# A change to a kernel

A Trainium2 kernel in raw Bass. Each change is traced through the code before it is run; then its result is given, and at the end why.

## The inputs

From the reference program:

~~~python
kernel_name = 'mk_recurrent_d1_jaxref_r2_c3c93b'
_drawn_inputs = setup_inputs
def setup_inputs(seed: int=0):
    np.random.seed(seed)
    _w = jnp.asarray
    def _L0_attn_setup():
        import jax, jax.numpy as jnp
        import numpy as np
        B, S, D, O = (8, 1024, 512, 512)
        key = jax.random.key(seed)
        k_in, k_a, k_bc = jax.random.split(key, 3)
        inputs = jax.random.normal(k_in, (B, S, D), dtype=jnp.float32)
        A = jax.random.uniform(k_a, (D,), minval=-0.99, maxval=0.99, dtype=jnp.float32)
        BC = jax.random.normal(k_bc, (D, O), dtype=jnp.float32) / D
        return {'inputs': inputs, 'A': A, 'BC': BC}
    _L0_attn_in = _L0_attn_setup()
    def _L0_ffn_setup():
        import jax, jax.numpy as jnp
        import numpy as np
        B, S, H, E = (2, 4096, 512, 8)
        SCALE = 0.5
        key = jax.random.key(seed)
        k1, k2 = jax.random.split(key)
        x = jax.random.normal(k1, (B, S, H), dtype=jnp.float32)
        gate_w = jax.random.normal(k2, (E, H), dtype=jnp.float32) * 0.02
        coeff = SCALE * (1.0 + 0.05 * jnp.arange(E, dtype=jnp.float32))
        expert_w = coeff[:, None, None] * jnp.eye(H, dtype=jnp.float32)
        return {'x': x, 'gate_w': gate_w, 'expert_w': expert_w}
    _L0_ffn_in = _L0_ffn_setup()
    _d = {'L0_attn_inputs': _L0_attn_in['inputs'], 'L0_attn_A': _L0_attn_in['A'], 'L0_attn_BC': _L0_attn_in['BC'], 'L0_ffn_gate_w': _L0_ffn_in['gate_w'], 'L0_ffn_expert_w': _L0_ffn_in['expert_w']}
    _x0 = _d['L0_attn_inputs']
    _d['L0_attn_inputs'] = jax.random.normal(jax.random.fold_in(jax.random.key(seed), 1), (4, 2048, 512), dtype=_x0.dtype)
    del _x0
    return _d
def setup_inputs(seed=0):
    import zlib
    import numpy as np
    out = dict(_drawn_inputs(seed))
    spreads = {}
    factors = {}
    for name, (base, spread) in spreads.items():
        noise = np.random.default_rng([zlib.crc32(name.encode()), seed]).standard_normal(out[name].shape)
        drawn = base * np.exp(spread * noise) if base else spread * noise
        out[name] = jnp.asarray(drawn.astype(out[name].dtype))
    for name, factor in factors.items():
        out[name] = (out[name] * factor).astype(out[name].dtype)
    return out
~~~

## The kernel

This version passes the check below. Parts that the changes do not touch are left out, as marked.

~~~python
from contextlib import ExitStack
import numpy as np
import concourse.bass as bass
from concourse import mybir
ALU = mybir.AluOpType
ACT = mybir.ActivationFunctionType
AX = mybir.AxisListType
F32 = mybir.dt.float32
F32R = mybir.dt.float32r
BF16 = mybir.dt.bfloat16
I32 = mybir.dt.int32
P = 128
EPS = 1e-5
def bass_recurrent_routed(nc, x_in, a_in, bc_in, gate_in, expert_in, out):
    BATCH, SEQ, D = x_in.shape
    E = gate_in.shape[0]
    O = bc_in.shape[1]
    TOKENS = BATCH * SEQ
    CH = D // P
    TPG = 2
    GT = TPG * P
    GROUPS = TOKENS // GT
    GPB = SEQ // GT
    BLOCKS = E * CH
    TILES = TOKENS // P + E - 1
    XR = 4
    WR = 2
    RR = 6
    OR = 3
    LOOPS = TILES // RR - 1
    PAD = 16
    ROW = D + O + PAD
    LINE = 16
    COLS = P // CH
    TROWS = E * TOKENS // P + 8
    FILL = 256
    NEW = GT // P
    PLANNED = -(-TILES // 16) * 16
    LATE = 1
    FIRST = 4
    SIDE = 2
    Q = 32
    LAST = (GROUPS - 1) % 2
    EMPTY = TOKENS
    assert D == O and BLOCKS == GROUPS and CH == 4 and WR == 2 and GPB % 4 == 0 and GROUPS % 4 == 0
    rows = nc.dram_tensor("token_rows", (TOKENS, ROW), F32).ap()
    table = nc.dram_tensor("slot_table", (TROWS, P * LINE), I32).ap()
# ... lines 48 to 54 left out
    out_flat = out.rearrange("b s d -> (b s) d")
    w_e = expert_in.rearrange("e (f i r) (j q) -> e f j r i q", i=CH, r=Q, q=P)
    with ExitStack() as ctx:
        def sb(name, shape, dt):
            return ctx.enter_context(nc.sbuf_tensor(name, shape, dt))
        def sem(name):
            return ctx.enter_context(nc.semaphore(name))
# ... lines 62 to 66 left out
        a_col = sb("a_col", [P, CH], F32)
        split = sb("split", [P, 2, 2, CH * GT], F32R)
        xnt = sb("xnt", [P, CH, GT], F32)
        SIZES = {"x": XR * TPG * D, "hs": 2 * CH * GT, "s": 2 * TPG * (O + PAD), "w": WR * D}
        work = sb("work", [P, sum(SIZES.values())], F32)
        at = dict(zip(SIZES, np.cumsum([0, *SIZES.values()]).tolist()))
        def part(start, *shape):
            flat = work[:, start:start + int(np.prod(shape))]
            names = "abcd"[:len(shape)]
            if len(shape) == 1:
                return flat
            return flat.rearrange(f"p ({' '.join(names)}) -> p {' '.join(names)}", **dict(zip(names, shape)))
        x_sb = part(at["x"], XR, TPG, D)
        hs = part(at["hs"], 2, CH, GT)
# ... lines 81 to 88 left out
        o_sb = part(RR * ROW + 2 * D, OR, O)
        plan_at = RR * ROW + 2 * D + OR * O
        slot_tok = part(plan_at, TILES).bitcast(I32)
        assert plan_at >= at["w"] and plan_at + TILES <= sum(SIZES.values())
        blk_i = part(FIRST * ROW, P * LINE).bitcast(I32).rearrange("p (q w) -> p q w", w=LINE)
        assert FIRST * ROW >= 2 * TPG * D
        plan = xnt[:, :, :].rearrange("p c n -> p (c n)")
        sums_at = P + TILES * (E + 1)
        blk_f = plan[:, 0:P]
        past = plan[0:1, P:P + TILES * E].rearrange("p (j e) -> p j e", e=E)
        e_row_f = plan[0:1, P + TILES * E:sums_at]
        def sums(i, n=1):
            return plan[:, sums_at + i * E:sums_at + (i + n) * E]
        tile_i = sums(0, 2).rearrange("p (i e) -> p i e", i=2).bitcast(I32)
# ... lines 103 to 107 left out
        done2_n = sums(6 + FIRST, FIRST).rearrange("p (j e) -> p j e", j=FIRST)
        pick2 = sums(6 + 2 * FIRST, FIRST).rearrange("p (j i) -> p i j", j=FIRST)
        slot2 = sums(6 + 3 * FIRST, 1)[:, 0:FIRST].bitcast(I32)
        ids2_at = sums_at + (7 + 3 * FIRST) * E
        ids2 = plan[:, ids2_at:ids2_at + FIRST * LINE].bitcast(I32).rearrange("p (j w) -> p j w", w=LINE)
        assert ids2_at + FIRST * LINE <= CH * GT and FIRST <= E
        x2_hi = [split[:, v, 0, 0:D] for v in range(2)]
        x2_lo = [split[:, v, 1, 0:D] for v in range(2)]
        ident = sb("ident", [P, P], F32)
        before = sb("before", [P, P], BF16)
# ... lines 118 to 120 left out
        e_row = sb("e_row", [1, TILES], I32)
        score_sb = sb("score_sb", [P, GT], F32)
        score = sb("score", [P, TPG, E], F32)
# ... lines 124 to 135 left out
        top = sb("top", [P, TPG], F32)
        ranked = sb("ranked", [P, TPG, E], F32)
        first = sb("first", [P, TPG], F32)
        onehot = sb("onehot", [P, 2, TPG, E], BF16)
# ... lines 140 to 143 left out
        j_row = sb("j_row", [1, TILES], F32)
        j_first = sb("j_first", [P, FIRST], F32)
        slot_first = sb("slot_first", [P, FIRST], F32)
        pick = sb("pick", [P, 4], F32)
        blk_row = sb("blk_row", [P, 1], I32)
        def bank(name, n=1):
            return ctx.enter_context(nc.psum_tensor(name, [P, n, 512], F32))
        ps_xt = bank("ps_xt", 2)
# ... lines 152 to 155 left out
        USED = (CH - 1) * COLS + E
# ... lines 157 to 161 left out
        bank_score = ps_gate[:, 0, P + USED + E:P + USED + E + TPG * E].rearrange("p (t e) -> p t e", t=TPG)
        part_ps = ps_gate[:, 0, TPG * P:TPG * P + GT]
        slot_ps = ps_gate[:, 0, TPG * P:TPG * P + P]
# ... lines 165 to 183 left out
        blk_loaded = sem("blk_loaded")
# ... lines 185 to 208 left out
        lo_done = sem("lo_done")
# ... lines 210 to 216 left out
        gate_step = sem("gate_step")
# ... lines 218 to 223 left out
        wt_done = sem("wt_done")
# ... lines 225 to 230 left out
        blk_f_ready = sem("blk_f_ready")
        slot_turned = sem("slot_turned")
        slot_tok_ready = sem("slot_tok_ready")
        xn2_ready = sem("xn2_ready")
        x2_done = sem("x2_done")
        x2_hi_done = sem("x2_hi_done")
        x2_lo_done = sem("x2_lo_done")
        z_done = sem("z_done")
        silu_done = sem("silu_done")
        prod_done = sem("prod_done")
        o_ready = sem("o_ready")
        block = ctx.enter_context(nc.Block())
        def rounds(U, it, c, ring):
            return (U // ring) * it + c // ring
        def wait(engine, semaphore, count):
            if not (isinstance(count, int) and count <= 0):
                engine.wait_ge(semaphore, count)
        def block_of(whole, e, c):
            f = c % CH
            return whole[:, bass.ds(CH * (e + c // CH), CH), f * P:(f + 1) * P]
        @block.sync
        def _(sp):
            def load_x(it, c):
                nc.sync.dma_start(x_sb[:, c % XR], x_g[4 * it + c]).then_inc(x_loaded[c % XR], 16)
            def next_x(it, c):
                sp.wait_ge(xt_done, 4 * it + c + 1)
                load_x(it, c + XR)
            def copy_x(it, c):
                nc.sync.dma_start(rows_g[4 * it + c][:, :, 0:D], x_g[4 * it + c]).then_inc(x_copied, 16)
            def store_x(it, c):
                sp.wait_ge(x_loaded[c % XR], 16 * (rounds(4, it, c, XR) + 1))
                nc.sync.dma_start(rows_g[4 * it + c][:, :, 0:D], x_sb[:, c % XR]).then_inc(x_stored[c % XR], 16)
            def store_s(it, c):
                sp.wait_ge(s_taken, TPG * (4 * it + c + 1))
                sp.wait_ge(mv_taken, 4 * it + c + 1)
                nc.sync.dma_start(rows_g[4 * it + c][:, :, D:D + O + PAD], s_out[:, c % 2]).then_inc(s_stored[c % 2], 16)
            def empty(it, c):
                wait(sp, table_empty[c % 2], 16 * rounds(4, it, c, 2))
                nc.sync.dma_start(table_g[4 * it + c], empty_ids[0:NEW * P * LINE // FILL].unsqueeze(1).to_broadcast(
                    [NEW * P * LINE // FILL, E, FILL])).then_inc(table_empty[c % 2], 16)
            def load_w(it, c):
                wait(sp, wt_done, 4 * it + c - WR + 1)
                for j in range(CH):
                    nc.sync.dma_start(w_stage[Q * j:Q * (j + 1), c % WR].rearrange("r (i q) -> r i q", i=CH),
                                      w_e[it + c // CH, c % CH, j]).then_inc(w_loaded[c % WR], 16)
# ... lines 276 to 314 left out
        def _(pool):
# ... lines 316 to 344 left out
            def add_identity(it, c):
                f = Q * (c % CH)
                w = w_stage[:, c % WR, 0:Q]
                diagonal = bass.AP(w.tensor, w.offset, [w.ap[0], (P + Q, CH), (1, Q)])
                pool.wait_ge(w_loaded[c % WR], 16 * CH * (rounds(4, it, c, WR) + 1))
                nc.gpsimd.tensor_tensor(diagonal, diagonal, ident[:, f:f + Q].unsqueeze(1).to_broadcast([P, CH, Q]),
                                        ALU.add).then_inc(w_ready, 1)
            def count(it, c):
                pool.wait_ge(onehot_ready, 4 * it + c + 1)
                wait(pool, rank_done, 4 * it + c)
                wait(pool, seen_ready, 4 * it + c)
                nc.gpsimd.tensor_tensor(seen[:, (c + 1) % 2], seen[:, c % 2], onehot[:, c % 2],
                                        ALU.add).then_inc(seen_ready, 1)
            def low_part(it, c):
                pool.wait_ge(hi_done, 4 * it + c + 1)
                wait(pool, s_done, TPG * (4 * it + c - 1))
                nc.gpsimd.tensor_tensor(hs_lo[c % 2], hs[:, c % 2], hs_hi[c % 2],
                                        ALU.subtract).then_inc(lo_done, 1)
            def ids_of(u):
                return token_id[:, u].rearrange("p t w -> p (t w)")
            def next_ids(it, c):
                v = c % 2
                wait(pool, id_stored[v], 32 * rounds(4, it, c, 2))
                nc.gpsimd.tensor_tensor(ids_of(v), ids_of(v), id_step[:, 0:1].to_broadcast([P, TPG * LINE]),
                                        ALU.add).then_inc(id_ready, 1)
            def scatter_ids(it, c):
                u = c % 4
                pool.wait_ge(table_empty[c % 2], 16 * (rounds(4, it, c, 2) + 1))
                pool.wait_ge(id_ready, 4 * it + c + 1)
                pool.wait_ge(slot_ready, 4 * it + c + 1)
                for t in range(TPG):
                    nc.gpsimd.indirect_dma_start(
                        out=table_flat, out_offset=bass.IndirectOffsetOnAxis(ap=slot_id[:, u, t:t + 1], axis=0),
                        in_=token_id[:, c % 2, t], in_offset=None,
                        bounds_check=E * TOKENS - 1, oob_is_err=False).then_inc(id_stored[c % 2], 16)
            pool.wait_ge(bc_loaded, 16)
            nc.gpsimd.tensor_copy(bc_hi[:, SIDE:], bc_raw[:, SIDE:]).then_inc(bc_last_hi, 1)
            low_part(0, 0)
            pool.wait_ge(bc_lo_done, 2)
            nc.gpsimd.memset(s_out[:, :, :, O + 2:], 0.0).then_inc(pad_ready, 1)
            next_ids(0, 0)
            add_identity(0, 0)
            def group(it, c, left=2):
                count(it, c)
                if left >= 1:
                    low_part(it, c + 1)
                    next_ids(it, c + 1)
                scatter_ids(it, c)
                if left >= 1:
                    add_identity(it, c + 1)
# ... lines 395 to 402 left out
            for v in range(2):
                pool.wait_ge(id_stored[v], 32 * (GROUPS // 2))
            def first_ids(j):
                pool.wait_ge(slot2_ready, 1)
                nc.gpsimd.indirect_dma_start(
                    out=ids2[:, j], out_offset=None, in_=table_flat,
                    in_offset=bass.IndirectOffsetOnAxis(ap=slot2[:, j:j + 1], axis=0),
                    bounds_check=TROWS * P - 1, oob_is_err=False).then_inc(ids2_loaded[j], 16)
            def all_ids():
                pool.wait_ge(blk_row_ready, 1)
                pool.wait_ge(lo_done, GROUPS)
                pool.wait_ge(end_empty, 16)
                nc.gpsimd.indirect_dma_start(
                    out=blk_i[0:PLANNED].rearrange("p q w -> p (q w)"), out_offset=None, in_=table,
                    in_offset=bass.IndirectOffsetOnAxis(ap=blk_row[0:PLANNED, 0:1], axis=0),
                    bounds_check=TROWS - 1, oob_is_err=False).then_inc(blk_loaded, 16)
            def gather(it, c):
                u = c % RR
                n = RR * it + c
                pool.wait_ge(x_copied, 16 * (XR - 1))
                for v in range(XR):
                    pool.wait_ge(x_stored[v], 16 * (GROUPS // XR - (1 if v < XR - 1 else 0)))
                if n < FIRST:
                    pool.wait_ge(ids2_loaded[n], 16)
                    tok = ids2[:, n, 0:1]
                else:
                    pool.wait_ge(slot_tok_ready, 1)
                    wait(pool, o_ready, n - RR + 1)
                    tok = slot_tok[:, n:n + 1]
                nc.gpsimd.indirect_dma_start(
                    out=row_sb[:, u], out_offset=None, in_=rows,
                    in_offset=bass.IndirectOffsetOnAxis(ap=tok, axis=0),
                    bounds_check=TOKENS - 1, oob_is_err=False).then_inc(row_loaded[u], 16)
            def scatter(it, c):
                u = c % OR
                n = RR * it + c
                pool.wait_ge(slot_tok_ready, 1)
                pool.wait_ge(o_ready, n + 1)
                nc.gpsimd.indirect_dma_start(
                    out=out_flat, out_offset=bass.IndirectOffsetOnAxis(ap=slot_tok[:, n:n + 1], axis=0),
                    in_=o_sb[:, u], in_offset=None,
                    bounds_check=TOKENS - 1, oob_is_err=False).then_inc(out_stored[u], 16)
            first_ids(0)
            first_ids(1)
            for v in range(2):
                pool.wait_ge(s_stored[v], 16 * (GROUPS // 2 + (TPG - 1 if v == LAST else 0)))
            gather(0, 0)
            first_ids(2)
            all_ids()
            gather(0, 1)
            gather(0, 2)
            first_ids(3)
            for c in range(3, RR):
                gather(0, c)
            for c in range(TILES):
                scatter(0, c)
                if c + RR < TILES:
                    gather(0, c + RR)
            for u in range(OR):
                pool.wait_ge(out_stored[u], 16 * len(range(u, TILES, OR)))
        @block.scalar
        def _(act):
            def root(it, c):
                act.wait_ge(var_ready, 4 * it + c + 1)
                wait(act, shift_ready, 4 * it + c)
                nc.scalar.activation(std2[:, :], mv[:, c % 4, :, 1], ACT.Sqrt, bias=eps_col[:, 0:1],
                                     scale=4.0).then_inc(std_ready, 1)
            def normalise(it, c, t):
                if t == 0:
                    wait(act, x_stored[c % XR], 16 * (rounds(4, it, c, XR) - (1 if c % XR < XR - 1 else 0) + 1))
                    act.wait_ge(shift_ready, 4 * it + c + 1)
                xt = x_sb[:, c % XR, t]
                nc.scalar.activation(xt, xt, ACT.Identity, bias=shift[:, c % 2, t:t + 1],
                                     scale=mv[:, c % 4, t, 1:2]).then_inc(xn_ready, 1)
            def copy_tail(it, c):
                act.wait_ge(xt_done, 4 * it + c + 1)
                wait(act, part_done, 4 * it + c)
                nc.scalar.copy(xnt[:, CH // 2:], xt_ps[:, CH // 2:]).then_inc(xnt_tail, 1)
            def copy_head(it, c):
                act.wait_ge(scan_done, CH * (4 * it + c) + CH // 2)
                nc.scalar.copy(xnt[:, :CH // 2], xt_ps[:, :CH // 2]).then_inc(xnt_head, 1)
            def copy_parts(it, c):
                act.wait_ge(part_done, 4 * it + c + 1)
                wait(act, score_done, 4 * it + c)
                nc.scalar.copy(score_sb[:, :], part_ps).then_inc(part_copied, 1)
            def high_part(it, c):
                act.wait_ge(scan_done, CH * (4 * it + c + 1))
                wait(act, s_done, TPG * (4 * it + c - 1))
                nc.scalar.copy(hs_hi[c % 2], hs[:, c % 2]).then_inc(hi_done, 1)
            def block_high(it, c):
                act.wait_ge(wt_done, 4 * it + c + 1)
                nc.scalar.copy(block_of(w_hi, it, c), w_turned).then_inc(w_hi_done, 1)
            def take_s(it, c):
                v = c % 2
                wait(act, s_stored[v], 16 * rounds(4, it, c, 2))
                nc.scalar.copy(s_out[:, v, :, O:O + 2], mv[:, c % 4]).then_inc(mv_taken, 1)
                for t in range(TPG):
                    act.wait_ge(s_done, TPG * (4 * it + c) + t + 1)
                    nc.scalar.copy(s_out[:, v, t, 0:O], ps_s[:, 2 * v + t, :]).then_inc(s_taken, 1)
# ... lines 502 to 518 left out
            def group(it, c, left=3, start=False):
                if not start:
                    block_high(0, c - 1)
                if left >= 1:
                    copy_tail(it, c + 1)
                    copy_head(it, c + 1)
                if not start:
                    take_s(it, c - 1)
                if start:
                    copy_parts(0, 1)
                if left >= 1:
                    high_part(it, c + 1)
                if left >= 2:
                    normalise(it, c + 2, 0)
                if left >= 1 and not start:
                    copy_parts(it, c + 1)
                if left >= 2:
                    normalise(it, c + 2, 1)
                if left >= 3:
                    root(it, c + 3)
# ... lines 539 to 545 left out
            def high_x2(it, c):
                act.wait_ge(x2_done, RR * it + c + 1)
                wait(act, z_done, RR * it + c - 1)
                nc.scalar.copy(x2_hi[c % 2], x2_ps[c % 2]).then_inc(x2_hi_done, 1)
            def silu(it, c):
                act.wait_ge(z_done, RR * it + c + 1)
                wait(act, prod_done, RR * it + c - 1)
                nc.scalar.activation(g_ps[c % 2], z_ps[c % 2], ACT.Silu).then_inc(silu_done, 1)
            high_x2(0, 0)
            high_x2(0, 1)
# ... lines 556 to 560 left out
        def _(dve):
            U = GPB
            def statistics(it, c, start=False):
                if start:
                    dve.wait_ge(x_first, 16)
                else:
                    dve.wait_ge(x_loaded[c % XR], 16 * (rounds(U, it, c, XR) + 1))
                for t in range(TPG):
                    if start and t == 1:
                        dve.wait_ge(x_loaded[0], 16)
                    last = nc.vector.bn_stats(stats[:, t, :], x_sb[:, c % XR, t])
                last.then_inc(stats_done, 1)
            def variance(it, c):
                for t in range(TPG):
                    last = nc.vector.bn_aggr(mv[:, c % 4, t], stats[:, t, :])
                last.then_inc(var_ready, 1)
            def scan(it, c):
                n = U * it + c
                v = c % 2
                dve.wait_ge(xt_done, n + 1)
                wait(dve, lo_done, n - 1)
                wait(dve, scan_done, CH * n)
                for k in range(CH):
                    if k == CH // 2:
                        dve.wait_ge(xnt_tail, n + 1)
                    start = 0.0 if c % GPB == 0 else hs[:, 1 - v, k, GT - 1:GT]
                    nc.vector.tensor_tensor_scan(hs[:, v, k, :], a_col[:, k:k + 1].to_broadcast([P, GT]),
                                                 xt_ps[:, k, :], start, ALU.mult, ALU.add).then_inc(scan_done, 1)
            def deviation(it, c, step):
                n = U * it + c
                m = mv[:, c % 4]
                if step == 0:
                    dve.wait_ge(std_ready, n + 1)
                    nc.vector.reciprocal(half[:, :], std2[:, :]).then_inc(dev_step, 1)
                elif step == 1:
                    dve.wait_ge(dev_step, 4 * n + 1)
                    nc.vector.scalar_tensor_tensor(half[:, :], m[:, :, 1], EPS, half[:, :], ALU.add,
                                                   ALU.mult).then_inc(dev_step, 1)
                elif step == 2:
                    dve.wait_ge(dev_step, 4 * n + 2)
                    nc.vector.scalar_tensor_tensor(std[:, :], std2[:, :], 0.25, half[:, :], ALU.mult,
                                                   ALU.add).then_inc(dev_step, 1)
                elif step == 3:
                    dve.wait_ge(dev_step, 4 * n + 3)
                    nc.vector.reciprocal(m[:, :, 1], std[:, :]).then_inc(dev_step, 1)
                else:
                    dve.wait_ge(dev_step, 4 * n + 4)
                    wait(dve, xn_ready, TPG * (n - 1))
                    nc.vector.scalar_tensor_tensor(shift[:, c % 2], m[:, :, 0], -1.0, m[:, :, 1], ALU.mult,
                                                   ALU.mult).then_inc(shift_ready, 1)
            def place(it, c, step):
                n = U * it + c
                u = c % 4
                if step == 0:
                    dve.wait_ge(rank_done, n + 1)
                    nc.vector.tensor_tensor(placed[:, :, :], rank_ps, onehot[:, c % 2], ALU.mult).then_inc(gate_step, 1)
                else:
                    dve.wait_ge(gate_step, 5 * n + 5)
                    wait(dve, id_stored[c % 2], 32 * (rounds(U, it, c, 2) - 1))
                    with nc.allow_low_precision(reason="one whole number below 2**24 and zeros: the sum is exact"):
                        nc.vector.tensor_reduce(slot_id[:, u], placed[:, :, :], AX.X, ALU.add).then_inc(slot_ready, 1)
            def route(it, c, ahead, behind=True):
                n = U * it + c
                v = c % 2
                if ahead:
                    deviation(it, c + 2, 0)
                dve.wait_ge(score_done, n + 1)
                if behind:
                    place(it, c - 1, 0)
                points = bank_score if n < 3 or n == GROUPS - 1 else score
                nc.vector.tensor_reduce(points[:, :, :], score_ps.rearrange("p t k e -> p t e k"), AX.X,
                                        ALU.add).then_inc(gate_step, 1)
                if behind:
                    place(it, c - 1, 1)
                dve.wait_ge(gate_step, 5 * n + 1)
                nc.vector.tensor_reduce(top[:, :], points[:, :, :], AX.X, ALU.max).then_inc(gate_step, 1)
                if ahead:
                    deviation(it, c + 2, 1)
                dve.wait_ge(gate_step, 5 * n + 2)
                for t in range(TPG):
                    last = nc.vector.scalar_tensor_tensor(ranked[:, t], points[:, t], top[:, t:t + 1],
                                                          prio[:, t], ALU.is_equal, ALU.mult)
                last.then_inc(gate_step, 1)
                if ahead:
                    deviation(it, c + 2, 2)
                dve.wait_ge(gate_step, 5 * n + 3)
                nc.vector.tensor_reduce(first[:, :], ranked[:, :, :], AX.X, ALU.max).then_inc(gate_step, 1)
                if ahead:
                    deviation(it, c + 2, 3)
                dve.wait_ge(gate_step, 5 * n + 4)
                wait(dve, rank_done, n - 1)
                wait(dve, seen_ready, n - 1)
                for t in range(TPG):
                    last = nc.vector.tensor_scalar(onehot[:, v, t], ranked[:, t], first[:, t:t + 1], None,
                                                   ALU.is_equal)
                last.then_inc(onehot_ready, 1)
                if ahead:
                    deviation(it, c + 2, 4)
            def turn_w(c):
                dve.wait_ge(w_ready, c + 1)
                wait(dve, w_lo_done, c)
                nc.vector.transpose(w_blocks, w_stage[:, c % WR].rearrange("p (i k r) -> p i k r", i=CH, r=Q)
                                    ).then_inc(wt_done, 1)
            def block_low(it, c):
                n = U * it + c
                dve.wait_ge(w_hi_done, n + 1)
                nc.vector.tensor_tensor(block_of(w_lo, U // CH * it, c), w_turned, block_of(w_hi, U // CH * it, c),
                                        ALU.subtract).then_inc(w_lo_done, 1)
# ... lines 669 to 689 left out
            route(0, 0, False, behind=False)
            def group(it, c, left=3, start=False):
                if left >= 1:
                    scan(it, c + 1)
                if left == 1:
                    place(it, c, 0)
                    place(it, c, 1)
                if left == 0:
                    place(it, c, 0)
                    nc.vector.tensor_scalar(tile_i[:, 0], count_ps, float(P - 1), None, ALU.add).then_inc(plan_step, 1)
                    place(it, c, 1)
                if not start and left >= 1:
                    block_low(0, c - 1)
                if start:
                    for step in range(5):
                        deviation(0, 2, step)
                if left >= 3:
                    statistics(it, c + 3)
                    dve.wait_ge(stats_done, U * it + c + 4)
                    wait(dve, mv_taken, U * it + c)
                    dve.sem_inc(mv_free, 1)
                    variance(it, c + 3)
                if left >= 1:
                    turn_w(c)
                    route(it, c + 1, left >= 3, behind=left > 1)
            for c in range(GROUPS):
                group(0, c, left=GROUPS - 1 - c, start=(c == 0))
            def step(ins, k):
                ins.then_inc(plan_step, 1)
                dve.wait_ge(plan_step, k)
# ... lines 720 to 749 left out
            block_low(0, GROUPS - 1)
            def normalise(it, c):
                row = row_sb[:, c % RR]
                dve.wait_ge(row_loaded[c % RR], 16 * (rounds(RR, it, c, RR) + 1))
                wait(dve, x2_done, RR * it + c - 1)
                nc.vector.tensor_scalar(xn2[:, c % 2].rearrange("p (k j q) -> p j k q", k=CH, q=Q),
                                        row[:, 0:D].rearrange("p (j k q) -> p j k q", k=CH, q=Q),
                                        row[:, D + O:D + O + 1], row[:, D + O + 1:D + O + 2],
                                        ALU.subtract, ALU.mult).then_inc(xn2_ready, 1)
            def low_x2(it, c):
                dve.wait_ge(x2_hi_done, RR * it + c + 1)
                nc.vector.tensor_tensor(x2_lo[c % 2], x2_ps[c % 2], x2_hi[c % 2],
                                        ALU.subtract).then_inc(x2_lo_done, 1)
            def product(it, c):
                dve.wait_ge(silu_done, RR * it + c + 1)
                wait(dve, out_stored[c % OR], 16 * rounds(RR, it, c, OR))
                nc.vector.tensor_tensor(o_sb[:, c % OR], row_sb[:, c % RR, D:D + O], g_ps[c % 2],
                                        ALU.mult).then_inc(prod_done, 1)
            def residual(it, c):
                dve.wait_ge(prod_done, RR * it + c + 1)
                nc.vector.tensor_tensor(o_sb[:, c % OR], o_sb[:, c % OR], row_sb[:, c % RR, 0:D],
                                        ALU.add).then_inc(o_ready, 1)
            def tile(it, c, ahead=3):
                if ahead >= 3:
                    normalise(it, c + 3)
                if ahead >= 2:
                    low_x2(it, c + 2)
                product(it, c)
                residual(it, c)
            normalise(0, 0)
            low_x2(0, 0)
            dve.wait_ge(blk_loaded, 16)
            nc.vector.tensor_copy(blk_f[0:PLANNED], blk_i[0:PLANNED, :, 0]).then_inc(blk_f_ready, 1)
            normalise(0, 1)
            dve.wait_ge(slot_turned, 1)
            nc.vector.tensor_copy(slot_tok[:, :], slot_ps[:, 0:TILES]).then_inc(slot_tok_ready, 1)
            low_x2(0, 1)
            normalise(0, 2)
            for c in range(TILES):
                tile(0, c, ahead=TILES - 1 - c)
        @block.tensor
        def _(pe):
            pe.wait_ge(const_ready, 17)
            def turn_x(it, c):
                wait(pe, scan_done, CH * (4 * it + c))
                wait(pe, xnt_head, 4 * it + c)
                for t in range(TPG):
                    pe.wait_ge(xn_ready, TPG * (4 * it + c) + t + 1)
                    for k in range(CH):
                        last = nc.tensor.transpose(xt_ps[:, k, t * P:(t + 1) * P],
                                                   x_sb[:, c % XR, t, k * P:(k + 1) * P], ident[:, :])
                last.then_inc(xt_done, 1)
            def score_parts(it, c, placed=False):
                pe.wait_ge(xnt_tail, 4 * it + c + 1)
                pe.wait_ge(xnt_head, 4 * it + c + 1)
                wait(pe, slot_ready, 4 * it + c - (0 if placed else 1))
                wait(pe, onehot_ready, 4 * it + c)
                for k in range(CH):
                    last = nc.tensor.matmul(part_ps[k * COLS:(k + 1) * COLS], gate_col[:, k], xnt[:, k],
                                            start=True, stop=True)
                last.then_inc(part_done, 1)
            def scores(it, c):
                pe.wait_ge(part_copied, 4 * it + c + 1)
                for t in range(TPG):
                    last = nc.tensor.transpose(turned_ps[:, t, 0:USED], score_sb[0:USED, t * P:(t + 1) * P],
                                               ident[0:USED, 0:USED])
                last.then_inc(score_done, 1)
            def ranks(it, c, counted=False):
                pe.wait_ge(onehot_ready, 4 * it + c + 1)
                wait(pe, seen_ready, 4 * it + c)
                wait(pe, slot_ready, 4 * it + c)
                nc.tensor.matmul(rank_ps, ones[:, :], e_base[:, :, :], start=True, stop=False)
                for i in range(TPG):
# ... lines 823 to 835 left out
            def product_hi(it, c, t, first=False):
                v = c % 2
                if t == 0:
                    pe.wait_ge(hi_done, 4 * it + c + 1)
                    wait(pe, s_taken, TPG * (4 * it + c - 1))
                for k in range(CH):
                    if first and t == 0 and k % SIDE == 0:
                        pe.wait_ge(bc_lo_done, k // SIDE + 1)
                    left = hs_hi[v][:, k, t * P:(t + 1) * P]
                    nc.tensor.matmul(ps_s[:, 2 * v + t], left, bc_hi[:, k], start=(k == 0), stop=False)
                    nc.tensor.matmul(ps_s[:, 2 * v + t], left, bc_lo[:, k], start=False, stop=False)
            def product_lo(it, c, t):
                v = c % 2
                pe.wait_ge(lo_done, 4 * it + c + 1)
                for k in range(CH):
                    last = nc.tensor.matmul(ps_s[:, 2 * v + t], hs_lo[v][:, k, t * P:(t + 1) * P], bc_hi[:, k],
                                            start=False, stop=(k == CH - 1))
                last.then_inc(s_done, 1)
            def keep_warm(idle_bank, times):
                for _ in range(times):
                    nc.tensor.transpose(idle_bank[:, 0:P], ident[:, :], ident[:, :])
# ... lines 857 to 867 left out
            def group(it, c, first=False):
                if first:
                    product_hi(it, c, 0, first=(c == 0))
                    turn_x(it, c + 1)
                    product_hi(it, c, 1)
                    product_lo(it, c, 0)
                    score_parts(it, c + 1)
                else:
                    turn_x(it, c + 1)
                    product_hi(it, c, 0)
                    product_hi(it, c, 1)
                    score_parts(it, c + 1)
                    product_lo(it, c, 0)
                product_lo(it, c, 1)
                scores(it, c + 1)
                ranks(it, c)
# ... lines 884 to 902 left out
            product_lo(0, GROUPS - 1, 1)
            def stay_busy(times):
                for _ in range(times):
                    nc.tensor.matmul(x2_ps[1], w_hi[:, 0, 0:P], w_hi[:, 0], start=True, stop=True)
            stay_busy(18)
            pe.wait_ge(ids2_loaded[0], 16)
            stay_busy(17)
            def turn_x2(it, c):
                v = c % 2
                pe.wait_ge(xn2_ready, RR * it + c + 1)
                wait(pe, x2_lo_done, RR * it + c - 1)
                for k in range(CH):
                    last = nc.tensor.transpose(x2_ps[v][:, k * P:(k + 1) * P], xn2[:, v, k * P:(k + 1) * P],
                                               ident[:, :])
                last.then_inc(x2_done, 1)
            def turn_slots():
                pe.wait_ge(blk_f_ready, 1)
                nc.tensor.transpose(slot_ps[:, 0:PLANNED], blk_f[0:PLANNED],
                                    ident[0:PLANNED, 0:PLANNED]).then_inc(slot_turned, 1)
            def expert(it, c, e):
                v = c % 2
                pe.wait_ge(x2_lo_done, RR * it + c + 1)
                wait(pe, silu_done, RR * it + c - 1)
                for k in range(CH):
                    hi, lo = x2_hi[v][:, k * P:(k + 1) * P], x2_lo[v][:, k * P:(k + 1) * P]
                    wh, wl = w_hi[:, e * CH + k], w_lo[:, e * CH + k]
                    nc.tensor.matmul(z_ps[v], hi, wh, start=(k == 0), stop=False)
                    nc.tensor.matmul(z_ps[v], hi, wl, start=False, stop=False)
                    last = nc.tensor.matmul(z_ps[v], lo, wh, start=False, stop=(k == CH - 1))
                    if isinstance(it, int) and it + c == 0 and k == CH - 2:
                        turn_slots()
                last.then_inc(z_done, 1)
            def tile(it, c, ahead=True):
                e = nc.tensor.value_load(e_row[0:1, bass.ds(RR * it + c, 1)], min_val=0, max_val=E - 1)
                if ahead:
                    turn_x2(it, c + 1)
                expert(it, c, e)
            pe.wait_ge(e_row_ready, 1)
            pe.wait_ge(w_lo_done, BLOCKS)
            turn_x2(0, 0)
            stay_busy(6)
            tile(0, 0, ahead=False)
            turn_x2(0, 1)
            for c in range(1, RR):
                tile(0, c)
            with pe.Fori(1, LOOPS) as it:
                for c in range(RR):
                    tile(it, c)
            for c in range(RR * LOOPS, TILES):
                tile(0, c, ahead=c + 1 < TILES)
_INS = ["L0_attn_inputs", "L0_attn_A", "L0_attn_BC", "L0_ffn_gate_w", "L0_ffn_expert_w"]
def kernel(**inputs):
    import numpy as _np
    import concourse.bacc as _bacc
    from concourse import mybir as _mybir
    from concourse.bass_utils import run_bass_kernel_spmd as _run
    nc = _bacc.Bacc("TRN2", target_bir_lowering=False, num_devices=1)
    arrays, args = {}, []
    for name in _INS:
        a = _np.ascontiguousarray(inputs[name])
        arrays[f"in_{name}_dram"] = a
        args.append(nc.dram_tensor(f"in_{name}_dram", a.shape, _mybir.dt.from_np(a.dtype), kind="ExternalInput").ap())
    shape = inputs["L0_attn_inputs"].shape
    out = nc.dram_tensor("out_0_dram", shape, _mybir.dt.float32, kind="ExternalOutput").ap()
    bass_recurrent_routed(nc, *args, out)
    r = _run(nc, [arrays], core_ids=[0])
    return r.results[0]["out_0_dram"]
~~~

## The check

Each version is built for the chip and then run in the instruction-level simulator with its race detector on. The run must end, and the outputs must be finite and agree with the reference within bounds. A version can fail by a data race, a semaphore race, a deadlock, NaN or inf, wrong values, a read of memory that it has not written, or a refusal by the build. The simulator fills memory that was never written with NaN and refuses most reads of bytes that still belong to an earlier tile. The race detector takes semaphore waits and drains, with what follows from them, as order. Queue order serves between TensorE's matmuls and transposes, except in the row-tile case below; on another engine it does not order a compute instruction's write after an earlier compute instruction's read, whatever the distance. It also counts as data races, when nothing orders them, two engines on one PSUM bank and 32-partition quadrant, reads included; two matmuls from different row tiles of one tiling mode into one bank and quadrant; and two Pool instructions in which different Q7 cores both read or both write the same 16 partitions, the cores being counted from each operand's start partition. A wait on an engine's compute instruction covers its earlier compute instructions. Most reads of SBUF or PSUM bytes last written under another tensor's name are refused, padding included.

## Change 1, to the kernel above

~~~diff
--- before.py
+++ after.py
@@ -25,19 +25,19 @@
     TILES = TOKENS // P + E - 1
     XR = 4
     WR = 2
-    RR = 6
+    RR = 5
     OR = 3
-    LOOPS = TILES // RR - 1
     PAD = 16
     ROW = D + O + PAD
     LINE = 16
     COLS = P // CH
     TROWS = E * TOKENS // P + 8
-    FILL = 256
+    FILL = 128
     NEW = GT // P
     PLANNED = -(-TILES // 16) * 16
     LATE = 1
-    FIRST = 4
+    FIRST = 6
+    TURN = 6
     SIDE = 2
     Q = 32
     LAST = (GROUPS - 1) % 2
@@ -67,7 +67,7 @@
         a_col = sb("a_col", [P, CH], F32)
         split = sb("split", [P, 2, 2, CH * GT], F32R)
         xnt = sb("xnt", [P, CH, GT], F32)
-        SIZES = {"x": XR * TPG * D, "hs": 2 * CH * GT, "s": 2 * TPG * (O + PAD), "w": WR * D}
+        SIZES = {"x": XR * TPG * D, "hs": 2 * CH * GT, "s": 2 * TPG * (O + PAD), "w": WR * D, "end": 608}
         work = sb("work", [P, sum(SIZES.values())], F32)
         at = dict(zip(SIZES, np.cumsum([0, *SIZES.values()]).tolist()))
         def part(start, *shape):
@@ -89,9 +89,9 @@
         o_sb = part(RR * ROW + 2 * D, OR, O)
         plan_at = RR * ROW + 2 * D + OR * O
         slot_tok = part(plan_at, TILES).bitcast(I32)
-        assert plan_at >= at["w"] and plan_at + TILES <= sum(SIZES.values())
-        blk_i = part(FIRST * ROW, P * LINE).bitcast(I32).rearrange("p (q w) -> p q w", w=LINE)
-        assert FIRST * ROW >= 2 * TPG * D
+        assert plan_at >= at["s"] and plan_at + TILES + P * LINE <= sum(SIZES.values())
+        blk_i = part(sum(SIZES.values()) - P * LINE, P * LINE).bitcast(I32).rearrange("p (q w) -> p q w", w=LINE)
+        assert FIRST >= RR
         plan = xnt[:, :, :].rearrange("p c n -> p (c n)")
         sums_at = P + TILES * (E + 1)
         blk_f = plan[:, 0:P]
@@ -108,9 +108,10 @@
         done2_n = sums(6 + FIRST, FIRST).rearrange("p (j e) -> p j e", j=FIRST)
         pick2 = sums(6 + 2 * FIRST, FIRST).rearrange("p (j i) -> p i j", j=FIRST)
         slot2 = sums(6 + 3 * FIRST, 1)[:, 0:FIRST].bitcast(I32)
-        ids2_at = sums_at + (7 + 3 * FIRST) * E
-        ids2 = plan[:, ids2_at:ids2_at + FIRST * LINE].bitcast(I32).rearrange("p (j w) -> p j w", w=LINE)
-        assert ids2_at + FIRST * LINE <= CH * GT and FIRST <= E
+        pick = sums(7 + 3 * FIRST)[:, 0:4]
+        blk_row = sums(7 + 3 * FIRST)[:, 4:5].bitcast(I32)
+        assert sums_at + (8 + 3 * FIRST) * E <= CH * GT and FIRST <= E
+        ids2 = sb("ids2", [P, FIRST, LINE], I32)
         x2_hi = [split[:, v, 0, 0:D] for v in range(2)]
         x2_lo = [split[:, v, 1, 0:D] for v in range(2)]
         ident = sb("ident", [P, P], F32)
@@ -144,8 +145,6 @@
         j_row = sb("j_row", [1, TILES], F32)
         j_first = sb("j_first", [P, FIRST], F32)
         slot_first = sb("slot_first", [P, FIRST], F32)
-        pick = sb("pick", [P, 4], F32)
-        blk_row = sb("blk_row", [P, 1], I32)
         def bank(name, n=1):
             return ctx.enter_context(nc.psum_tensor(name, [P, n, 512], F32))
         ps_xt = bank("ps_xt", 2)
@@ -410,7 +409,7 @@
                     bounds_check=TROWS * P - 1, oob_is_err=False).then_inc(ids2_loaded[j], 16)
             def all_ids():
                 pool.wait_ge(blk_row_ready, 1)
-                pool.wait_ge(lo_done, GROUPS)
+                pool.wait_ge(wt_done, BLOCKS)
                 pool.wait_ge(end_empty, 16)
                 nc.gpsimd.indirect_dma_start(
                     out=blk_i[0:PLANNED].rearrange("p q w -> p (q w)"), out_offset=None, in_=table,
@@ -422,12 +421,12 @@
                 pool.wait_ge(x_copied, 16 * (XR - 1))
                 for v in range(XR):
                     pool.wait_ge(x_stored[v], 16 * (GROUPS // XR - (1 if v < XR - 1 else 0)))
+                wait(pool, o_ready, n - RR + 1)
                 if n < FIRST:
                     pool.wait_ge(ids2_loaded[n], 16)
                     tok = ids2[:, n, 0:1]
                 else:
                     pool.wait_ge(slot_tok_ready, 1)
-                    wait(pool, o_ready, n - RR + 1)
                     tok = slot_tok[:, n:n + 1]
                 nc.gpsimd.indirect_dma_start(
                     out=row_sb[:, u], out_offset=None, in_=rows,
@@ -436,23 +435,25 @@
             def scatter(it, c):
                 u = c % OR
                 n = RR * it + c
-                pool.wait_ge(slot_tok_ready, 1)
+                if n >= FIRST:
+                    pool.wait_ge(slot_tok_ready, 1)
+                tok = ids2[:, n, 0:1] if n < FIRST else slot_tok[:, n:n + 1]
                 pool.wait_ge(o_ready, n + 1)
                 nc.gpsimd.indirect_dma_start(
-                    out=out_flat, out_offset=bass.IndirectOffsetOnAxis(ap=slot_tok[:, n:n + 1], axis=0),
+                    out=out_flat, out_offset=bass.IndirectOffsetOnAxis(ap=tok, axis=0),
                     in_=o_sb[:, u], in_offset=None,
                     bounds_check=TOKENS - 1, oob_is_err=False).then_inc(out_stored[u], 16)
             first_ids(0)
             first_ids(1)
             for v in range(2):
                 pool.wait_ge(s_stored[v], 16 * (GROUPS // 2 + (TPG - 1 if v == LAST else 0)))
-            gather(0, 0)
-            first_ids(2)
+            for c in range(FIRST - 2):
+                gather(0, c)
+                if c < FIRST - 3:
+                    first_ids(c + 2)
             all_ids()
-            gather(0, 1)
-            gather(0, 2)
-            first_ids(3)
-            for c in range(3, RR):
+            first_ids(FIRST - 1)
+            for c in range(FIRST - 2, RR):
                 gather(0, c)
             for c in range(TILES):
                 scatter(0, c)
@@ -522,11 +523,13 @@
                 if left >= 1:
                     copy_tail(it, c + 1)
                     copy_head(it, c + 1)
+                if left == 1:
+                    high_part(0, c + 1)
                 if not start:
                     take_s(it, c - 1)
                 if start:
                     copy_parts(0, 1)
-                if left >= 1:
+                if left >= 2:
                     high_part(it, c + 1)
                 if left >= 2:
                     normalise(it, c + 2, 0)
@@ -574,7 +577,7 @@
                 for t in range(TPG):
                     last = nc.vector.bn_aggr(mv[:, c % 4, t], stats[:, t, :])
                 last.then_inc(var_ready, 1)
-            def scan(it, c):
+            def scan(it, c, between=False):
                 n = U * it + c
                 v = c % 2
                 dve.wait_ge(xt_done, n + 1)
@@ -582,6 +585,9 @@
                 wait(dve, scan_done, CH * n)
                 for k in range(CH):
                     if k == CH // 2:
+                        if between:
+                            place(it, c - 1, 0)
+                            place(it, c - 1, 1)
                         dve.wait_ge(xnt_tail, n + 1)
                     start = 0.0 if c % GPB == 0 else hs[:, 1 - v, k, GT - 1:GT]
                     nc.vector.tensor_tensor_scan(hs[:, v, k, :], a_col[:, k:k + 1].to_broadcast([P, GT]),
@@ -627,7 +633,7 @@
                 dve.wait_ge(score_done, n + 1)
                 if behind:
                     place(it, c - 1, 0)
-                points = bank_score if n < 3 or n == GROUPS - 1 else score
+                points, order = (bank_score, bank_score) if n < 3 or n == GROUPS - 1 else (score, ranked)
                 nc.vector.tensor_reduce(points[:, :, :], score_ps.rearrange("p t k e -> p t e k"), AX.X,
                                         ALU.add).then_inc(gate_step, 1)
                 if behind:
@@ -638,20 +644,20 @@
                     deviation(it, c + 2, 1)
                 dve.wait_ge(gate_step, 5 * n + 2)
                 for t in range(TPG):
-                    last = nc.vector.scalar_tensor_tensor(ranked[:, t], points[:, t], top[:, t:t + 1],
+                    last = nc.vector.scalar_tensor_tensor(order[:, t], points[:, t], top[:, t:t + 1],
                                                           prio[:, t], ALU.is_equal, ALU.mult)
                 last.then_inc(gate_step, 1)
                 if ahead:
                     deviation(it, c + 2, 2)
                 dve.wait_ge(gate_step, 5 * n + 3)
-                nc.vector.tensor_reduce(first[:, :], ranked[:, :, :], AX.X, ALU.max).then_inc(gate_step, 1)
+                nc.vector.tensor_reduce(first[:, :], order[:, :, :], AX.X, ALU.max).then_inc(gate_step, 1)
                 if ahead:
                     deviation(it, c + 2, 3)
                 dve.wait_ge(gate_step, 5 * n + 4)
                 wait(dve, rank_done, n - 1)
                 wait(dve, seen_ready, n - 1)
                 for t in range(TPG):
-                    last = nc.vector.tensor_scalar(onehot[:, v, t], ranked[:, t], first[:, t:t + 1], None,
+                    last = nc.vector.tensor_scalar(onehot[:, v, t], order[:, t], first[:, t:t + 1], None,
                                                    ALU.is_equal)
                 last.then_inc(onehot_ready, 1)
                 if ahead:
@@ -690,10 +696,7 @@
             route(0, 0, False, behind=False)
             def group(it, c, left=3, start=False):
                 if left >= 1:
-                    scan(it, c + 1)
-                if left == 1:
-                    place(it, c, 0)
-                    place(it, c, 1)
+                    scan(it, c + 1, between=left == 1)
                 if left == 0:
                     place(it, c, 0)
                     nc.vector.tensor_scalar(tile_i[:, 0], count_ps, float(P - 1), None, ALU.add).then_inc(plan_step, 1)
@@ -777,16 +780,18 @@
                 product(it, c)
                 residual(it, c)
             normalise(0, 0)
+            normalise(0, 1)
             low_x2(0, 0)
-            dve.wait_ge(blk_loaded, 16)
-            nc.vector.tensor_copy(blk_f[0:PLANNED], blk_i[0:PLANNED, :, 0]).then_inc(blk_f_ready, 1)
-            normalise(0, 1)
-            dve.wait_ge(slot_turned, 1)
-            nc.vector.tensor_copy(slot_tok[:, :], slot_ps[:, 0:TILES]).then_inc(slot_tok_ready, 1)
+            normalise(0, 2)
             low_x2(0, 1)
-            normalise(0, 2)
             for c in range(TILES):
+                if c == 2:
+                    dve.wait_ge(blk_loaded, 16)
+                    nc.vector.tensor_copy(blk_f[0:PLANNED], blk_i[0:PLANNED, :, 0]).then_inc(blk_f_ready, 1)
                 tile(0, c, ahead=TILES - 1 - c)
+                if c == 2:
+                    dve.wait_ge(slot_turned, 1)
+                    nc.vector.tensor_copy(slot_tok[:, :], slot_ps[:, 0:TILES]).then_inc(slot_tok_ready, 1)
         @block.tensor
         def _(pe):
             pe.wait_ge(const_ready, 17)
@@ -909,8 +914,8 @@
             stay_busy(17)
             def turn_x2(it, c):
                 v = c % 2
-                pe.wait_ge(xn2_ready, RR * it + c + 1)
-                wait(pe, x2_lo_done, RR * it + c - 1)
+                pe.wait_ge(xn2_ready, TURN * it + c + 1)
+                wait(pe, x2_lo_done, TURN * it + c - 1)
                 for k in range(CH):
                     last = nc.tensor.transpose(x2_ps[v][:, k * P:(k + 1) * P], xn2[:, v, k * P:(k + 1) * P],
                                                ident[:, :])
@@ -921,34 +926,32 @@
                                     ident[0:PLANNED, 0:PLANNED]).then_inc(slot_turned, 1)
             def expert(it, c, e):
                 v = c % 2
-                pe.wait_ge(x2_lo_done, RR * it + c + 1)
-                wait(pe, silu_done, RR * it + c - 1)
+                pe.wait_ge(x2_lo_done, TURN * it + c + 1)
+                wait(pe, silu_done, TURN * it + c - 1)
                 for k in range(CH):
                     hi, lo = x2_hi[v][:, k * P:(k + 1) * P], x2_lo[v][:, k * P:(k + 1) * P]
                     wh, wl = w_hi[:, e * CH + k], w_lo[:, e * CH + k]
                     nc.tensor.matmul(z_ps[v], hi, wh, start=(k == 0), stop=False)
                     nc.tensor.matmul(z_ps[v], hi, wl, start=False, stop=False)
                     last = nc.tensor.matmul(z_ps[v], lo, wh, start=False, stop=(k == CH - 1))
-                    if isinstance(it, int) and it + c == 0 and k == CH - 2:
-                        turn_slots()
                 last.then_inc(z_done, 1)
             def tile(it, c, ahead=True):
-                e = nc.tensor.value_load(e_row[0:1, bass.ds(RR * it + c, 1)], min_val=0, max_val=E - 1)
+                e = nc.tensor.value_load(e_row[0:1, bass.ds(TURN * it + c, 1)], min_val=0, max_val=E - 1)
                 if ahead:
                     turn_x2(it, c + 1)
                 expert(it, c, e)
             pe.wait_ge(e_row_ready, 1)
             pe.wait_ge(w_lo_done, BLOCKS)
             turn_x2(0, 0)
-            stay_busy(6)
-            tile(0, 0, ahead=False)
-            turn_x2(0, 1)
-            for c in range(1, RR):
+            stay_busy(4)
+            for c in range(TURN):
                 tile(0, c)
-            with pe.Fori(1, LOOPS) as it:
-                for c in range(RR):
+                if c == 2:
+                    turn_slots()
+            with pe.Fori(1, TILES // TURN - 1) as it:
+                for c in range(TURN):
                     tile(it, c)
-            for c in range(RR * LOOPS, TILES):
+            for c in range(TURN * (TILES // TURN - 1), TILES):
                 tile(0, c, ahead=c + 1 < TILES)
 _INS = ["L0_attn_inputs", "L0_attn_A", "L0_attn_BC", "L0_ffn_gate_w", "L0_ffn_expert_w"]
 def kernel(**inputs):
~~~

### Trace

1. Hunks in order.
 - Constants: RR 6 to 5, `LOOPS` dropped, FILL 256 to 128, FIRST 4 to 6, TURN = 6 added.
 - `SIZES` gains "end" of 608 words. `blk_i` moves to the tail of `work`.
 - `pick` and `blk_row` move into `plan` (xnt). `ids2` becomes its own tensor.
 - `all_ids` waits `wt_done` in place of `lo_done`.
 - `gather` always waits `o_ready`. `scatter` uses `ids2` below tile 6. The Pool prologue is reordered.
 - ACT: `high_part(31)` moves ahead of `take_s(29)`.
 - DVE: `place(30)` moves inside `scan(31)`. `order` replaces `ranked`, in PSUM for n<3 and n=31. The slot table conversion moves to tile 2.
 - PE: indices use TURN, and `turn_slots` comes after tile 2.

2. Layout of `work`. x is 0..4096, hs 4096..6144, s 6144..8256, w 8256..9280, end 9280..9888. With RR=5: rows 0..5200, xn2 5200..6224, o_sb 6224..7760, slot_tok 7760..7831, blk_i 7840..9888. The assertion gives 7760+71+2048 = 9879 <= 9888 and 7760 >= 6144. The second-phase parts are disjoint.

3. Does `all_ids` overwrite live bytes? `blk_i` covers the end of `s_out[:,1,1]`, all of w_stage and "end". The s reads are closed by `pool.wait_ge(s_stored[v], ...)`, which comes earlier on Pool. The w reads are closed by `pool.wait_ge(wt_done, BLOCKS)`: 32 transposes, each after its `w_ready`. Nothing is left unordered there.

4. With the `lo_done` wait gone, is hs still protected? `gather(0,3)` writes 3120..4160 and so reaches hs[0] words 0..63; `gather(0,4)` writes 4160..5200. The full `s_stored` counts need `s_taken` 64, hence `s_done` 64. `product_lo(31)` waits `lo_done` 32, which follows `hi_done` 32, which follows `scan_done` 128 and so `xt_done` 32. Pool low parts, ACT copies, scans and x transposes are therefore finished. The same chain covers xn2, o_sb and slot_tok through `row_loaded` and `blk_loaded`.

5. Row ring of 5. Gather 5 reuses row 0 and waits `o_ready` 1; gather 6 waits 2; gather 70 waits 66. `o_ready` comes from `residual`, which follows product and normalise of the old tile. The moved wait matters exactly for n=5 < FIRST, and it is present.

6. `ids2`: `first_ids` runs for 0,1; then 2,3,4 after gathers 0,1,2; then 5 after `all_ids`. Gather n waits `ids2_loaded[n]`, so the later scatter n on Pool reads landed bytes under the same tensor name. Tiles 0..5 are among at least 64 real tiles, so their table rows are below 512 and were emptied or filled before the `id_stored` waits.

7. `plan`: sums_at = 128+71*9 = 767. slot2 starts at 767+192 = 959, and pick/blk_row at 967..975, within 1024. The old xnt reader is `score_parts(31)`, on PE before `rank_done` 32, which `place(31,0)` waits on. The writers of pick and blk_row are in omitted lines; placed in the planning steps they come after that.

8. Deadlock around tile 2? DVE before c=2 needs tiles 0 and 1: low_x2(2) and low_x2(3) come from PE `turn_x2` in tiles 1 and 2, both before `turn_slots`. DVE then waits `blk_loaded`; Pool issued `all_ids` before gather 4, so nothing from DVE blocks it. `blk_f_ready` frees `turn_slots`. DVE tile 2 needs row 5, and gather 5 comes after scatter 0, which needs only `o_ready` 1 and ids2. It also needs turn_x2(4) from PE tile 3, after `turn_slots`; its xn2 came in DVE tile 1. Then `slot_turned` gives `slot_tok_ready`, freeing gather 6, which normalise(6) in DVE tile 3 needs. The order is acyclic.

9. DVE prologue: normalise 0, 1, low 0, normalise 2 (x2_done 1), low 1. PE turns 0, then 1 in tile 0 ahead of expert 0. turn_x2(1) needs only xn2_ready 2; expert 0 needs x2_lo 1. This closes. The PE loop counts stay 10 and 60..70 with TURN=6, and slot parity is kept because 6 is even.

10. `order` in PSUM: DVE writes fp32 in place, reading one PSUM input and `prio`. The Trainium skill's PSUM page allows 4-byte VectorE writes and at most one PSUM tensor input; both hold. In-place writing follows `gate_step` 5n+2, so the top reduction has read. The bank is now used until `onehot`. The next `score_parts(n+1)` has `wait(pe, onehot_ready, ...)` for group n, and `ranks(n)` waits `onehot_ready` n+1. ranks(n-1) finishes before points are written, by `place(n-1,0)`. ACT's `copy_parts` follows the next part_done. The next DVE write is reached through score_done, behind that same onehot wait.

11. Does `place(30)` inside `scan(31)` form a cycle with the earlier `high_part(31)`? scan k=0,1 release `copy_head`. Place needs `rank_done` 31 and gate_step 31*4+31 = 155. `high_part` needs all of scan, and `copy_parts(31)` comes after it; a cycle arises if ranks(30) came after scores(31). The tail order is partly left out, but `placed=True` makes score_parts(31) wait slot_ready 31, and only group 30 is placed before the next group's route. That points to ranks(30) ahead of score_parts(31). `take_s(29)` delayed feeds only product_hi(31) through s_taken 60, which needs hi_done 32 anyway.

12. FILL: 2*128*16/128 = 32 source partitions, broadcast to [32,8,128]. The declaration of `empty_ids` and the views in `table_g` are left out; 32 partitions is legal.

13. Space: `work` grows by 2432 bytes and `ids2` takes 384 bytes outside plan; pick and blk_row leave, and a narrower FILL can shrink `empty_ids`. The total cannot be formed from the printed lines, though two large expert arrays may make it tight.

14. Weighing: no unordered access, cycle or unwritten read was found. The riskiest new access is `gather(0,3)` and `gather(0,4)` over hs without a direct `lo_done` wait; the `s_stored` wait closes it through the chain in step 4. What remains is the omitted tail order, leftover uses of `LOOPS`, and space. The forecast is that the version passes.

Verdict before the run: it passes the check (chance of passing: 77 in 100).

### Result

The version passed the check. It also gave the right result on a Trainium2 chip.

## Why change 1 passed

A near version failed with a data race:

~~~text
RaceCondition: Single-core race (core 0)
WRITE(work) without proper synchronization with prior op WRITE(work) that updates blk_loaded to 16, but this WRITE only waited on blk_loaded >= 0. The prior op is SDMA packets on SWDGE queue 0 (qPoolDynamic) engines 0,1,2,3,4,5,6,7,8,9,10,11,12,13,14,15 (#73 on engine 0).
Prior Instruction I-1070 :  PL DMACopy out=[dt.int32@work_set+7264:[[9312, 80], [1, 2048]]] in=[dt.int32@slot_table_set:[[2048, 520], [1, 2048]], dt.int32@blk_row_set:[[1, 80], [1, 1]], R[Pool_val_519_1068]] queue=qPoolDynamic mode=Copy oob_is_err=False cce_op=AluOpType.bypass single_packet=False ant_dge_precooked=False  update:S[blk_loaded]+=16
[cut]
~~~

From that version to this one (the hunks that bear on the fault; 10 others are left out):

~~~diff
--- before.py
+++ after.py
@@ -26,7 +26,6 @@
     XR = 4
     WR = 2
-    RR = 6
+    RR = 5
     OR = 3
-    LOOPS = TILES // RR - 1
     PAD = 16
     ROW = D + O + PAD
@@ -68,5 +68,5 @@
         split = sb("split", [P, 2, 2, CH * GT], F32R)
         xnt = sb("xnt", [P, CH, GT], F32)
-        SIZES = {"x": XR * TPG * D, "hs": 2 * CH * GT, "s": 2 * TPG * (O + PAD), "w": WR * D, "end": 32}
+        SIZES = {"x": XR * TPG * D, "hs": 2 * CH * GT, "s": 2 * TPG * (O + PAD), "w": WR * D, "end": 608}
         work = sb("work", [P, sum(SIZES.values())], F32)
         at = dict(zip(SIZES, np.cumsum([0, *SIZES.values()]).tolist()))
@@ -90,7 +90,7 @@
         plan_at = RR * ROW + 2 * D + OR * O
         slot_tok = part(plan_at, TILES).bitcast(I32)
-        assert plan_at >= at["w"] and plan_at + TILES <= sum(SIZES.values())
-        blk_i = part(RR * ROW + 2 * D, P * LINE).bitcast(I32).rearrange("p (q w) -> p q w", w=LINE)
-        assert FIRST == RR and RR * ROW + 2 * D >= at["s"]
+        assert plan_at >= at["s"] and plan_at + TILES + P * LINE <= sum(SIZES.values())
+        blk_i = part(sum(SIZES.values()) - P * LINE, P * LINE).bitcast(I32).rearrange("p (q w) -> p q w", w=LINE)
+        assert FIRST >= RR
         plan = xnt[:, :, :].rearrange("p c n -> p (c n)")
         sums_at = P + TILES * (E + 1)
~~~

The place most easily broken is the new home of `blk_i`. `all_ids` fills it by a DMA that DVE awaits only at `c == 2` with `dve.wait_ge(blk_loaded, 16)`, while products 0 and 1 already write `o_sb`. The code keeps these apart by `part(sum(SIZES.values()) - P * LINE, P * LINE)` and the assertion `plan_at + TILES + P * LINE <= sum(SIZES.values())`. With RR = 5, `o_sb` is words 6224 to 7760, `slot_tok` 7760 to 7831 and `blk_i` 7840 to 9888.

In the near version RR was 6 and `blk_i` began at `RR * ROW + 2 * D` = 6240 + 1024 = 7264, the very start of `o_sb` (7264 to 8800). The message prints `work_set+7264` and a row of 9312 words, which is 9280 plus the old "end" of 32. The later write "only waited on blk_loaded >= 0". It is likely `product(0, 0)` into `o_sb[:, 0]`; the message does not name it.

The rule comes from the message: a write over the destination of an earlier DMA must be ordered after that DMA's completion, as by a wait on that DMA's semaphore or by what follows from such a wait. The DMA skill page agrees that only the full increment means that the data landed. In the kernel before the change, `blk_i` lay at 4160 to 6208, clear of `o_sb`, and DVE awaited `blk_loaded` before its first product.

The trace in hindsight. The forecast was right. Step 2 decided it: "The second-phase parts are disjoint", with 6224..7760 and 7840..9888, recounts correctly. Step 14 nevertheless ranks the gathers over hs as riskiest; the near run shows `blk_i` against `o_sb`.

Step 11 is false in "feeds only product_hi(31)": `take_s(29)` also feeds `store_s` of group 29, which waits for `s_taken` 60 and `mv_taken` 30. Step 9's "loop counts stay 10" is false as trips: 10 is the bound, so there are nine, covering tiles 6 to 59. Step 8's "nothing from DVE blocks it" is too broad: `all_ids` waits for `wt_done`, which `turn_w` on DVE raises, though earlier in DVE's own order than its wait for `blk_loaded`.

Step 11's order of ranks and its `placed=True` call, step 7's planning writers and step 12's views rest on left-out lines. The pass settles, for the simulator, the doubts about the tail order, leftover `LOOPS` and space; the chip's result was right too.

To carry over. When a buffer moves inside a shared tensor and the wait on the DMA that fills it moves later, recompute the word ranges of everything written before that wait and not ordered before the DMA, with the new ring sizes, and check that none overlaps the DMA's destination.
